# First full single-core kernel for a post-LN layer: rotary state-space mixer with gated RMS norm, then a top-2 expert FFN with a shared expert

A Trainium2 kernel in raw Bass, reviewed for correctness before it was run.

## The reference

~~~python
import numpy as np
import jax
import jax.numpy as jnp
def _softmax(x, axis=-1):
    return jax.nn.softmax(x, axis=axis)
def _gelu(x):
    return jax.nn.gelu(x, approximate=True)
def _silu(x):
    return jax.nn.silu(x)
def _sigmoid(x):
    return jax.nn.sigmoid(x)
def _layernorm(x, axis=-1, eps=1e-05):
    m = jnp.mean(x, axis=axis, keepdims=True)
    v = jnp.var(x, axis=axis, keepdims=True)
    return (x - m) / jnp.sqrt(v + eps)
def _scatter_add(tgt, idx, src, axis=0):
    return tgt.at[idx].add(src)
def _segment_sum(src, seg, n):
    return jax.ops.segment_sum(src, seg, n)
kernel_name = 'mk_seq_postln_d1_jaxref_r8_65a276'
def setup_inputs(seed: int=0):
    np.random.seed(seed)
    _w = jnp.asarray
    def _L0_attn_setup():
        import jax, jax.numpy as jnp
        import numpy as np
        B_SZ, SEQ, D_MODEL = (2, 64, 128)
        EXPAND, HEAD_DIM = (2, 64)
        D_INNER = EXPAND * D_MODEL
        N_HEADS = D_INNER // HEAD_DIM
        D_STATE = 64
        EPS = 1e-06
        PROJ_DIM = 2 * D_INNER + 2 * N_HEADS * D_STATE + N_HEADS
        def _rope(x, theta):
            x0, x1 = (x[..., 0::2], x[..., 1::2])
            c, s = (jnp.cos(theta), jnp.sin(theta))
            y = jnp.stack([x0 * c - x1 * s, x0 * s + x1 * c], axis=-1)
            return y.reshape(x.shape)
        key = jax.random.key(seed)
        k = jax.random.split(key, 5)
        return {'hidden': jax.random.normal(k[0], (B_SZ, SEQ, D_MODEL), jnp.float32), 'W_in': 0.02 * jax.random.normal(k[1], (D_MODEL, PROJ_DIM), jnp.float32), 'dt_bias': 0.5 * jax.random.normal(k[2], (N_HEADS,), jnp.float32), 'A_log': 0.5 * jax.random.normal(k[3], (N_HEADS,), jnp.float32), 'norm_weight': jnp.ones((D_INNER,), jnp.float32), 'W_out': 0.02 * jax.random.normal(k[4], (D_INNER, D_MODEL), jnp.float32)}
    _L0_attn_in = _L0_attn_setup()
    def _L0_ffn_setup():
        import jax, jax.numpy as jnp
        import numpy as np
        D_MODEL = 128
        D_FF = 512
        N_EXP = 8
        TOP_K = 2
        def _gelu(x):
            return jax.nn.gelu(x, approximate=False)
        key = jax.random.key(seed)
        ks = jax.random.split(key, 12)
        s = 0.02
        return {'x': jax.random.normal(ks[0], (4, 256, D_MODEL), dtype=jnp.float32), 'shared_w1': jax.random.normal(ks[1], (D_MODEL, D_FF), dtype=jnp.float32) * s, 'shared_b1': jnp.zeros((D_FF,), jnp.float32), 'shared_w2': jax.random.normal(ks[2], (D_FF, D_MODEL), dtype=jnp.float32) * s, 'shared_b2': jnp.zeros((D_MODEL,), jnp.float32), 'router_w': jax.random.normal(ks[3], (D_MODEL, N_EXP), dtype=jnp.float32) * s, 'router_b': jnp.zeros((N_EXP,), jnp.float32), 'exp_w1': jax.random.normal(ks[4], (N_EXP, D_MODEL, D_FF), dtype=jnp.float32) * s, 'exp_b1': jnp.zeros((N_EXP, D_FF), jnp.float32), 'exp_w2': jax.random.normal(ks[5], (N_EXP, D_FF, D_MODEL), dtype=jnp.float32) * s, 'exp_b2': jnp.zeros((N_EXP, D_MODEL), jnp.float32)}
    _L0_ffn_in = _L0_ffn_setup()
    _d = {'L0_attn_hidden': _L0_attn_in['hidden'], 'L0_attn_W_in': _L0_attn_in['W_in'], 'L0_attn_dt_bias': _L0_attn_in['dt_bias'], 'L0_attn_A_log': _L0_attn_in['A_log'], 'L0_attn_norm_weight': _L0_attn_in['norm_weight'], 'L0_attn_W_out': _L0_attn_in['W_out'], 'L0_ffn_shared_w1': _L0_ffn_in['shared_w1'], 'L0_ffn_shared_b1': _L0_ffn_in['shared_b1'], 'L0_ffn_shared_w2': _L0_ffn_in['shared_w2'], 'L0_ffn_shared_b2': _L0_ffn_in['shared_b2'], 'L0_ffn_router_w': _L0_ffn_in['router_w'], 'L0_ffn_router_b': _L0_ffn_in['router_b'], 'L0_ffn_exp_w1': _L0_ffn_in['exp_w1'], 'L0_ffn_exp_b1': _L0_ffn_in['exp_b1'], 'L0_ffn_exp_w2': _L0_ffn_in['exp_w2'], 'L0_ffn_exp_b2': _L0_ffn_in['exp_b2']}
    _x0 = _d['L0_attn_hidden']
    _d['L0_attn_hidden'] = jax.random.normal(jax.random.fold_in(jax.random.key(seed), 1), (8, 256, 128), dtype=_x0.dtype)
    del _x0
    return _d
def reference(L0_attn_hidden, L0_attn_W_in, L0_attn_dt_bias, L0_attn_A_log, L0_attn_norm_weight, L0_attn_W_out, L0_ffn_shared_w1, L0_ffn_shared_b1, L0_ffn_shared_w2, L0_ffn_shared_b2, L0_ffn_router_w, L0_ffn_router_b, L0_ffn_exp_w1, L0_ffn_exp_b1, L0_ffn_exp_w2, L0_ffn_exp_b2):
    def _L0_attn_ref(hidden, W_in, dt_bias, A_log, norm_weight, W_out):
        import jax, jax.numpy as jnp
        import numpy as np
        B_SZ, SEQ, D_MODEL = (2, 64, 128)
        EXPAND, HEAD_DIM = (2, 64)
        D_INNER = EXPAND * D_MODEL
        N_HEADS = D_INNER // HEAD_DIM
        D_STATE = 64
        EPS = 1e-06
        PROJ_DIM = 2 * D_INNER + 2 * N_HEADS * D_STATE + N_HEADS
        def _rope(x, theta):
            x0, x1 = (x[..., 0::2], x[..., 1::2])
            c, s = (jnp.cos(theta), jnp.sin(theta))
            y = jnp.stack([x0 * c - x1 * s, x0 * s + x1 * c], axis=-1)
            return y.reshape(x.shape)
        b, l, _ = hidden.shape
        proj = hidden @ W_in
        hn = N_HEADS * D_STATE
        z = proj[..., :D_INNER]
        xr = proj[..., D_INNER:2 * D_INNER].reshape(b, l, N_HEADS, HEAD_DIM)
        Bm = proj[..., 2 * D_INNER:2 * D_INNER + hn].reshape(b, l, N_HEADS, D_STATE)
        Cm = proj[..., 2 * D_INNER + hn:2 * D_INNER + 2 * hn].reshape(b, l, N_HEADS, D_STATE)
        dt = jax.nn.softplus(proj[..., -N_HEADS:] + dt_bias)
        A = -jnp.exp(A_log)
        alpha = jnp.exp(dt * A)
        beta = 0.5 * dt * alpha
        gamma = 0.5 * dt
        half = D_STATE // 2
        inv_freq = 1.0 / 10000.0 ** (jnp.arange(half, dtype=jnp.float32) / half)
        theta = jnp.cumsum(dt, axis=1)[..., None] * inv_freq
        Bm = _rope(Bm, theta)
        Cm = _rope(Cm, theta)
        Bp = jnp.pad(Bm[:, :-1], ((0, 0), (1, 0), (0, 0), (0, 0)))
        xp = jnp.pad(xr[:, :-1], ((0, 0), (1, 0), (0, 0), (0, 0)))
        tl = lambda t: jnp.moveaxis(t, 1, 0)
        xs = (tl(xr), tl(Bm), tl(Cm), tl(Bp), tl(xp), tl(alpha), tl(beta), tl(gamma))
        h0 = jnp.zeros((b, N_HEADS, D_STATE, HEAD_DIM), hidden.dtype)
        def step(h, inp):
            x_t, B_t, C_t, Bprev, xprev, a, bt, g = inp
            h = a[..., None, None] * h + bt[..., None, None] * jnp.einsum('bhn,bhp->bhnp', Bprev, xprev) + g[..., None, None] * jnp.einsum('bhn,bhp->bhnp', B_t, x_t)
            y = jnp.einsum('bhn,bhnp->bhp', C_t, h)
            return (h, y)
        _, ys = jax.lax.scan(step, h0, xs)
        y = jnp.moveaxis(ys, 0, 1).reshape(b, l, D_INNER)
        y = y * jax.nn.silu(z)
        rms = jnp.sqrt(jnp.mean(y * y, axis=-1, keepdims=True) + EPS)
        y = y / rms * norm_weight
        return y @ W_out
    def _L0_ffn_ref(x, shared_w1, shared_b1, shared_w2, shared_b2, router_w, router_b, exp_w1, exp_b1, exp_w2, exp_b2):
        import jax, jax.numpy as jnp
        import numpy as np
        D_MODEL = 128
        D_FF = 512
        N_EXP = 8
        TOP_K = 2
        def _gelu(x):
            return jax.nn.gelu(x, approximate=False)
        leading = x.shape[:-1]
        d = x.shape[-1]
        xf = x.reshape(-1, d)
        T = xf.shape[0]
        h_shared = _gelu(xf @ shared_w1 + shared_b1) @ shared_w2 + shared_b2
        logits = xf @ router_w + router_b
        routing = jax.nn.softmax(logits, axis=-1)
        sel_w, sel_idx = jax.lax.top_k(routing, TOP_K)
        sel_w = sel_w / (jnp.sum(sel_w, axis=-1, keepdims=True) + 1e-09)
        combine = jnp.zeros((T, N_EXP), routing.dtype)
        combine = combine.at[jnp.arange(T)[:, None], sel_idx].add(sel_w)
        residual = jnp.zeros_like(xf)
        for e in range(N_EXP):
            h = _gelu(xf @ exp_w1[e] + exp_b1[e])
            y = h @ exp_w2[e] + exp_b2[e]
            residual = residual + combine[:, e:e + 1] * y
        out = h_shared + residual
        return out.reshape(*leading, d)
    x = L0_attn_hidden
    x = _layernorm(x + _L0_attn_ref(x, L0_attn_W_in, L0_attn_dt_bias, L0_attn_A_log, L0_attn_norm_weight, L0_attn_W_out), axis=-1)
    x = _layernorm(x + _L0_ffn_ref(x, L0_ffn_shared_w1, L0_ffn_shared_b1, L0_ffn_shared_w2, L0_ffn_shared_b2, L0_ffn_router_w, L0_ffn_router_b, L0_ffn_exp_w1, L0_ffn_exp_b1, L0_ffn_exp_w2, L0_ffn_exp_b2), axis=-1)
    return x
_drawn_inputs = setup_inputs
def setup_inputs(seed=0):
    import zlib
    import numpy as np
    out = dict(_drawn_inputs(seed))
    spreads = {'L0_attn_norm_weight': (1.0, 0.2),
     'L0_ffn_shared_b1': (0.0, 0.362),
     'L0_ffn_shared_b2': (0.0, 0.1),
     'L0_ffn_router_b': (0.0, 0.1),
     'L0_ffn_exp_b1': (0.0, 0.486),
     'L0_ffn_exp_b2': (0.0, 0.1)}
    factors = {}
    for name, (base, spread) in spreads.items():
        noise = np.random.default_rng([zlib.crc32(name.encode()), seed]).standard_normal(out[name].shape)
        drawn = base * np.exp(spread * noise) if base else spread * noise
        out[name] = jnp.asarray(drawn.astype(out[name].dtype))
    for name, factor in factors.items():
        out[name] = (out[name] * factor).astype(out[name].dtype)
    return out
~~~

## The kernel

A first version; none has passed the check yet.

The kernel computes the whole layer on one core with hand-placed semaphores. The recurrence becomes a masked decay-weighted attention over each 256-token sequence: the two-term input rule folds into a per-key weight `gx` and a diagonal correction `nratio`. Eight sequences run through a three-deep software pipeline (`steps`/`step`) across PE, ACT, DVE and Pool, mostly inside runtime loops. The FFN then streams nine weight sets through two slots, applies gates broadcast from DRAM, accumulates in feature-major form, and finishes with a layer norm.

~~~python
from contextlib import ExitStack
import numpy as np
import concourse.bass as bass
from concourse import mybir
ALU = mybir.AluOpType
ACT = mybir.ActivationFunctionType
F32 = mybir.dt.float32
AX_X = mybir.AxisListType.X
P = 128
NSEQ, L = 8, 256
T = NSEQ * L
NT = T // P
H, HD = 4, 64
HALF = 32
DI = H * HD
FF, NE = 512, 8
FC = FF // P
CH = 512
NCH = T // CH
Z0, X0, B0, C0, DT0 = 0, DI, 2 * DI, 3 * DI, 4 * DI
RMS_EPS, LN_EPS = 1e-6, 1e-5
MAGIC = 12582912.0
TURN = 6.283185005187988
FAR = 1e30
def build(nc, hidden, w_in, w_dt, dt_bias, a_log, norm_w, w_out, inv_freq, w1, w2,
          router_w, router_b, comb_dram, out):
    ctx = ExitStack()
    with ctx:
        def sb(name, shape, dt=F32):
            return ctx.enter_context(nc.sbuf_tensor(name, shape, dt))
        def sem(name):
            return ctx.enter_context(nc.semaphore(name))
        hid = sb("hid", [P, NT, P])
        hidT = sb("hidT", [P, T])
        win = sb("win", [P, 4 * DI + H])
        wdt = sb("wdt", [P, P])
        wout = sb("wout", [P, 2, P])
        vecs = sb("vecs", [P, 16])
        half = sb("half", [P, 4])
        epsr = sb("epsr", [P, 2])
        epsl = sb("epsl", [P, 4])
        rw = sb("rw", [P, NE])
        rb = sb("rb", [P, NE])
        ident = sb("ident", [P, P])
        sel = sb("sel", [P, H, P])
        ones = sb("ones", [P, L])
        dt = sb("dt", [P, T])
        cum = sb("cum", [P, T])
        cosT = sb("cosT", [P, T])
        sinT = sb("sinT", [P, T])
        sc1 = sb("sc1", [P, T])
        sc2 = sb("sc2", [P, T])
        cumK = sb("cumK", [P, NT, H])
        dtK = sb("dtK", [P, NT, H])
        gK = sb("gK", [P, NT, H])
        gx = sb("gx", [P, NT, H])
        nratio = sb("nratio", [P, NT, H])
        hTb = sb("hTb", [P, L])
        th = sb("th", [P, 2, DI])
        szr = sb("szr", [P, 4, DI])
        xs = sb("xs", [P, 4, DI])
        U = sb("U", [P, 4, L])
        V = sb("V", [P, 4, L])
        R = sb("R", [P, 4, L])
        Bm = sb("Bm", [P, H, 2, L])
        D = sb("D", [P, H, 3, P])
        E = sb("E", [P, H, 3, P])
        DI0 = sb("DI0", [P, 2, H, P])
        Pm = sb("Pm", [P, H, 3, P])
        yg = sb("yg", [P, 2, DI])
        sq = sb("sq", [P, DI])
        ssq = sb("ssq", [P, 2])
        rms = sb("rms", [P, 2])
        yT = sb("yT", [P, 2, 2, P])
        x1p = sb("x1p", [P, 2, P])
        st = sb("st", [P, 2, 6])
        mv = sb("mv", [P, 2, 2])
        rstd = sb("rstd", [P, 2])
        x1 = sb("x1", [P, 2, P])
        x1Tb = sb("x1Tb", [P, L])
        x1T = sb("x1T", [P, T])
        logits = sb("logits", [P, NT, NE])
        rt = sb("rt", [P, 8, NT, NE])
        rs = sb("rs", [P, 8, NT])
        iota8 = sb("iota8", [P, NT, NE])
        combT = sb("combT", [P, P])
        w1r = sb("w1r", [P, 2, FF + FC + 1])
        w2r = sb("w2r", [P, 2, FC, P])
        tmp = sb("tmp", [P, 2, CH])
        fst = sb("fst", [P, 4, 6])
        fmv = sb("fmv", [P, 4, 2])
        frs = sb("frs", [P, 4])
        outb = sb("outb", [P, NT, P])
        cbc = [cosT, sinT]
        g = [sc1, sc2]
        acc = dt
        ps = ctx.enter_context(nc.psum_tensor("ps", [P, 8, 512], F32))
        Zb = ps[:, 0, :]
        BCb = ps[:, 1:3, :].rearrange("p a b -> p (a b)").rearrange("p (f t) -> p f t", t=L)
        S0b = ps[:, 3:5, :].rearrange("p a b -> p (a b)").rearrange("p (h t) -> p h t", t=L)
        S1b = ps[:, 5, :].rearrange("p (h t) -> p h t", t=P)
        Yb = ps[:, 6, :].rearrange("p (j f) -> p j f", j=2)
        Mb = ps[:, 7, :]
        dtb = ps[:, 4:8, :].rearrange("p a b -> p (a b)")
        s_hid = [sem(f"s_hid{q}") for q in range(4)]
        s_w = sem("s_w")
        s_vec = sem("s_vec")
        s_rw = sem("s_rw")
        s_cst = sem("s_cst")
        s_id = sem("s_id")
        s_hT = sem("s_hT")
        s_hTc = sem("s_hTc")
        s_dtp = sem("s_dtp")
        s_abs = sem("s_abs")
        s_A = sem("s_A")
        s_Aneg = sem("s_Aneg")
        s_wo = sem("s_wo")
        s_mx = sem("s_mx")
        s_dt = sem("s_dt")
        s_gs = sem("s_gs")
        s_cum = sem("s_cum")
        s_tab = sem("s_tab")
        s_absr = sem("s_absr")
        s_cos = sem("s_cos")
        s_sin = sem("s_sin")
        s_tk = sem("s_tk")
        s_tkc = sem("s_tkc")
        s_rat = sem("s_rat")
        s_hTb = sem("s_hTb")
        s_zx = sem("s_zx")
        s_th = sem("s_th")
        s_xs = sem("s_xs")
        s_sz = sem("s_sz")
        s_bc = sem("s_bc")
        s_uv = sem("s_uv")
        s_rope = sem("s_rope")
        s_bm = sem("s_bm")
        s_cb = sem("s_cb")
        s_D = sem("s_D")
        s_Dm = sem("s_Dm")
        s_di = sem("s_di")
        s_E = sem("s_E")
        s_Em = sem("s_Em")
        s_S = sem("s_S")
        s_P = sem("s_P")
        s_pv = sem("s_pv")
        s_yg = sem("s_yg")
        s_ssq = sem("s_ssq")
        s_rm = sem("s_rm")
        s_yT = sem("s_yT")
        s_yTc = sem("s_yTc")
        s_o = sem("s_o")
        s_x1p = sem("s_x1p")
        s_st = sem("s_st")
        s_mv = sem("s_mv")
        s_rstd = sem("s_rstd")
        s_x1 = sem("s_x1")
        s_x1T = sem("s_x1T")
        s_x1Tb = sem("s_x1Tb")
        s_x1Tc = sem("s_x1Tc")
        s_lg = sem("s_lg")
        s_lgc = sem("s_lgc")
        s_rt = sem("s_rt")
        s_rte = sem("s_rte")
        s_cT = sem("s_cT")
        s_cTc = sem("s_cTc")
        s_cd = sem("s_cd")
        s_cbc = [sem(f"s_cbc{q}") for q in range(2)]
        s_we = [sem(f"s_we{q}") for q in range(2)]
        s_h = sem("s_h")
        s_g = sem("s_g")
        s_O = sem("s_O")
        s_ob = sem("s_ob")
        s_acc = sem("s_acc")
        s_ft = sem("s_ft")
        s_fst = sem("s_fst")
        s_fmv = sem("s_fmv")
        s_frs = sem("s_frs")
        s_fin = sem("s_fin")
        s_out = sem("s_out")
        block = ctx.enter_context(nc.Block())
        NVEC = 8
        @block.sync
        def _(sp):
            hv = hidden.rearrange("(n p) d -> p n d", p=P)
            for q in range(4):
                sp.dma_start(hid[:, 4 * q:4 * q + 4, :], hv[:, 4 * q:4 * q + 4, :]).then_inc(s_hid[q], 16)
            def load_expert(e, slot):
                sp.dma_start(w1r[:, slot, :], w1[e]).then_inc(s_we[slot], 16)
                sp.dma_start(w2r[:, slot, :, :], w2[e].rearrange("(c p) d -> p c d", p=P)).then_inc(s_we[slot], 16)
            def load_combine(e, slot):
                src = comb_dram.rearrange("(n e) t -> e n t", e=NE)[e]
                sp.dma_start(cbc[slot][:, :].rearrange("p (n t) -> p n t", t=P),
                             src[None, :, :].broadcast_to([P, NT, P])).then_inc(s_cbc[slot], 16)
            load_expert(0, 0)
            load_expert(1, 1)
            sp.wait_ge(s_cTc, 1)
            sp.dma_start(comb_dram, combT[:, :]).then_inc(s_cd, 16)
            sp.wait_ge(s_cd, 16)
            load_combine(0, 0)
            load_combine(1, 1)
            with sp.Fori(1, NE // 2) as k:
                for slot in range(2):
                    sp.wait_ge(s_acc, 8 * k + 4 * slot - 4)
                    load_expert(2 * k + slot, slot)
                    load_combine(2 * k + slot, slot)
            sp.wait_ge(s_acc, 4 * (NE - 1))
            load_expert(NE, 0)
            ov = out.rearrange("(n p) d -> p n d", p=P)
            for c in range(NCH):
                sp.wait_ge(s_fin, 4 * (c + 1))
                sp.dma_start(ov[:, 4 * c:4 * c + 4, :], outb[:, 4 * c:4 * c + 4, :]).then_inc(s_out, 16)
            sp.wait_ge(s_out, 16 * NCH)
        @block.gpsimd
        def _(pool):
            gp = nc.gpsimd
            gp.memset(ident[:, :], 0.0).then_inc(s_cst, 1)
            gp.memset(sel[:, :, :], 0.0).then_inc(s_cst, 1)
            pool.wait_ge(s_cst, 2)
            gp.affine_select(out=ident[:, :], in_=ident[:, :], compare_op=ALU.not_equal, fill=1.0,
                             base=0, pattern=[[-1, P]], channel_multiplier=1).then_inc(s_id, 1)
            gp.affine_select(out=sel[:, :, :], in_=sel[:, :, :], compare_op=ALU.not_equal, fill=1.0,
                             base=0, pattern=[[-HALF, H], [0, P]], channel_multiplier=1).then_inc(s_id, 1)
            gp.memset(ones[:, :], 1.0).then_inc(s_cst, 1)
            gp.memset(half[:, :], -0.5).then_inc(s_cst, 1)
            gp.memset(epsr[:, :], RMS_EPS).then_inc(s_cst, 1)
            gp.memset(epsl[:, :], LN_EPS).then_inc(s_cst, 1)
            gp.memset(Bm[:, :, :, :], 0.0).then_inc(s_cst, 1)
            gp.iota(iota8[:, :, :], pattern=[[0, NT], [1, NE]], base=0, channel_multiplier=0,
                    allow_small_or_imprecise_dtypes=True).then_inc(s_cst, 1)
            pool.wait_ge(s_dt, 4)
            gp.tensor_copy(sc1[:, T - 1:T], dt[:, T - 1:T]).then_inc(s_gs, 1)
            gp.tensor_tensor(sc1[:, 0:T - 1], dt[:, 0:T - 1], dt[:, 1:T], ALU.add).then_inc(s_gs, 1)
            def rotate(b):
                pool.wait_ge(s_uv, 2 * b + 2)
                if not isinstance(b, int) or b > 0:
                    pool.wait_ge(s_S, b)
                    pool.wait_ge(s_bm, 4 * b)
                gp.tensor_tensor(R[:, 0::2, :], U[:, 0::2, :], V[:, 1::2, :], ALU.subtract).then_inc(s_rope, 1)
                gp.tensor_tensor(R[:, 1::2, :], V[:, 0::2, :], U[:, 1::2, :], ALU.add).then_inc(s_rope, 1)
            def distances(b):
                for j in range(2):
                    if j == 1:
                        pool.wait_ge(s_D, 2 * b + 2)
                    elif not isinstance(b, int) or b > 0:
                        pool.wait_ge(s_Em, 2 * b)
                    else:
                        pool.wait_ge(s_rat, 5)
                    gp.tensor_tensor(DI0[:, j, :, :], ident[:, :].rearrange("p (o t) -> p o t", o=1).broadcast_to([P, H, P]),
                                     nratio[:, bass.ds(2 * b + j, 1), :].rearrange("p o h -> p h o").broadcast_to([P, H, P]),
                                     ALU.mult).then_inc(s_di, 1)
                for j in range(2):
                    gp.affine_select(out=D[:, :, 2 * j, :], in_=D[:, :, 2 * j, :], compare_op=ALU.is_ge,
                                     fill=FAR, base=0, pattern=[[0, H], [1, P]],
                                     channel_multiplier=-1).then_inc(s_Dm, 1)
            def diagonal(b):
                pool.wait_ge(s_E, 4 * b + 4)
                pool.wait_ge(s_di, 2 * b + 2)
                for j in range(2):
                    gp.tensor_tensor(E[:, :, 2 * j, :], E[:, :, 2 * j, :], DI0[:, j, :, :],
                                     ALU.subtract).then_inc(s_Em, 1)
            def rms_rows(b):
                pool.wait_ge(s_ssq, 2 * b + 2)
                if not isinstance(b, int) or b > 0:
                    pool.wait_ge(s_x1p, 2 * b)
                gp.tensor_tensor(rms[:, :], ssq[:, :], epsr[:, :], ALU.add).then_inc(s_rm, 1)
                pool.wait_ge(s_rm, 2 * b + 1)
                gp.tensor_tensor(rms[:, :], rms[:, :], half[:, 0:2], ALU.pow).then_inc(s_rm, 1)
            def ln_rows(b):
                pool.wait_ge(s_mv, 2 * b + 2)
                if not isinstance(b, int) or b > 0:
                    pool.wait_ge(s_x1, 2 * b)
                gp.tensor_tensor(rstd[:, :], mv[:, :, 1], epsl[:, 0:2], ALU.add).then_inc(s_rstd, 1)
                pool.wait_ge(s_rstd, 2 * b + 1)
                gp.tensor_tensor(rstd[:, :], rstd[:, :], half[:, 0:2], ALU.pow).then_inc(s_rstd, 1)
            def step(k, now=True, nxt=True, last=True):
                if last:
                    rms_rows(k - 1)
                if now:
                    distances(k)
                if last:
                    ln_rows(k - 1)
                if now:
                    diagonal(k)
                if nxt:
                    rotate(k + 1)
            steps(pool, step)
            for c in range(NCH):
                pool.wait_ge(s_fmv, 4 * c + 4)
                if c > 0:
                    pool.wait_ge(s_fin, 4 * c)
                gp.tensor_tensor(frs[:, :], fmv[:, :, 1], epsl[:, :], ALU.add).then_inc(s_frs, 1)
                pool.wait_ge(s_frs, 2 * c + 1)
                gp.tensor_tensor(frs[:, :], frs[:, :], half[:, :], ALU.pow).then_inc(s_frs, 1)
        @block.scalar
        def _(act):
            ac = nc.scalar
            act.dma_start(wdt[:, :], w_dt).then_inc(s_w, 16)
            act.dma_start(win[:, :], w_in).then_inc(s_w, 16)
            act.dma_start(vecs[:, 0:1], dt_bias).then_inc(s_vec, 16)
            act.dma_start(vecs[:, 1:2], inv_freq).then_inc(s_vec, 16)
            act.dma_start(vecs[:, 2:6], a_log).then_inc(s_vec, 16)
            act.dma_start(vecs[:, 6:8], norm_w).then_inc(s_vec, 16)
            act.dma_start(wout[:, :, :], w_out.rearrange("(c p) d -> p c d", p=P)).then_inc(s_vec, 16)
            act.dma_start(rw[:, :], router_w).then_inc(s_rw, 16)
            act.dma_start(rb[:, :], router_b).then_inc(s_rw, 16)
            act.wait_ge(s_vec, 80)
            ac.activation(vecs[:, 8:12], vecs[:, 2:6], ACT.Exp).then_inc(s_A, 1)
            act.wait_ge(s_dtp, 4)
            ac.activation(sc1[:, :], dtb, ACT.Abs, bias=vecs[:, 0:1]).then_inc(s_abs, 1)
            act.wait_ge(s_abs, 1)
            ac.activation(sc2[:, :], sc1[:, :], ACT.Exp, scale=-1.0).then_inc(s_abs, 1)
            act.wait_ge(s_abs, 2)
            for q in range(4):
                ac.activation(sc2[:, q * 512:(q + 1) * 512], sc2[:, q * 512:(q + 1) * 512], ACT.Ln,
                              bias=1.0).then_inc(s_abs, 1)
            act.wait_ge(s_tab, 3)
            ac.activation(sinT[:, :], sc2[:, :], ACT.Sin, scale=-TURN).then_inc(s_sin, 1)
            ac.activation(cosT[:, :], sc2[:, :], ACT.Abs).then_inc(s_absr, 1)
            act.wait_ge(s_absr, 1)
            act.wait_ge(s_Aneg, 2)
            ac.activation(cosT[:, :], cosT[:, :], ACT.Sin, scale=-TURN, bias=vecs[:, 12:13]).then_inc(s_cos, 1)
            def next_tile(b):
                if not isinstance(b, int) or b > 0:
                    act.wait_ge(s_zx, 2 * b)
                    act.wait_ge(s_bc, b)
                ac.copy(hTb[:, :], hidT[:, bass.ts(b, L)]).then_inc(s_hTb, 1)
            def gate(b):
                for j in range(2):
                    act.wait_ge(s_zx, 2 * b + j + 1)
                    if not isinstance(b, int) or b > 0:
                        act.wait_ge(s_sz, 2 * b + j - 1)
                    ac.activation(th[:, j, :], Zb[:, 0:DI], ACT.Tanh, scale=0.5).then_inc(s_th, 1)
            def mask(b):
                act.wait_ge(s_rope, 2 * b + 2)
                if not isinstance(b, int) or b > 0:
                    act.wait_ge(s_S, b)
                else:
                    act.wait_ge(s_cst, 7)
                for h in range(H):
                    rows = slice(HALF * h, HALF * h + HALF)
                    ac.copy(Bm[rows, h, :, :], R[rows, 0:2, :]).then_inc(s_bm, 1)
            def exponentials(b):
                act.wait_ge(s_Dm, 2 * b + 2)
                if not isinstance(b, int) or b > 0:
                    act.wait_ge(s_P, 2 * b)
                for h in range(H):
                    ac.activation(E[:, h, :, :], D[:, h, :, :], ACT.Exp, scale=vecs[:, 2 + h:3 + h]).then_inc(s_E, 1)
            def squares(b):
                act.wait_ge(s_yg, b + 1)
                if not isinstance(b, int) or b > 0:
                    act.wait_ge(s_rm, 2 * b)
                for j in range(2):
                    ac.activation(sq[:, :], yg[:, j, :], ACT.Square, scale=DI ** -0.5, accum_out=ssq[:, j:j + 1]).then_inc(s_ssq, 1)
                    act.wait_ge(s_ssq, 2 * b + j + 1)
            def copy_yT(b):
                act.wait_ge(s_yT, b + 1)
                ac.copy(yT[:, :, :, :].rearrange("p j c t -> p (j c t)"), Mb).then_inc(s_yTc, 1)
            def copy_x1T(b):
                act.wait_ge(s_x1T, b + 1)
                ac.copy(x1Tb[:, :], Mb[:, 0:L]).then_inc(s_x1Tb, 1)
                act.wait_ge(s_x1Tb, b + 1)
                ac.copy(x1T[:, bass.ts(b, L)], x1Tb[:, :]).then_inc(s_x1Tc, 1)
            def step(k, now=True, nxt=True, last=True):
                if last:
                    squares(k - 1)
                    copy_yT(k - 1)
                if nxt:
                    next_tile(k + 1)
                    gate(k + 1)
                if now:
                    exponentials(k)
                if last:
                    copy_x1T(k - 1)
                if nxt:
                    mask(k + 1)
            steps(act, step)
            act.wait_ge(s_rt, 7)
            ac.activation(rt[:, 2, :, :], rt[:, 1, :, :], ACT.Exp).then_inc(s_rte, 1)
            def gelu(u, slot, par):
                for f in range(FC):
                    act.wait_ge(s_h, 4 * u + f + 1)
                    ac.activation(g[par][:, f * CH:(f + 1) * CH], ps[:, f, :], ACT.Gelu,
                                  bias=w1r[:, slot, FF + f:FF + f + 1]).then_inc(s_g, 1)
            with act.Fori(0, NE // 2) as k:
                for j in range(8):
                    gelu(8 * k + j, j // 4, j % 2)
            for j in range(4):
                gelu(4 * NE + j, 0, j % 2)
        @block.vector
        def _(dve):
            v = nc.vector
            for q in range(4):
                dve.wait_ge(s_hT, q + 1)
                v.tensor_copy(hidT[:, 512 * q:512 * q + 512], ps[:, q, :]).then_inc(s_hTc, 1)
            dve.wait_ge(s_vec, 80)
            dve.wait_ge(s_A, 1)
            v.tensor_scalar(vecs[:, 2:6], vecs[:, 8:12], -1.0, None, ALU.mult).then_inc(s_Aneg, 1)
            v.memset(vecs[:, 12:13], float(np.pi / 2)).then_inc(s_Aneg, 1)
            for c in range(2):
                v.tensor_scalar(wout[:, c, :], wout[:, c, :], vecs[:, 6 + c:7 + c], None, ALU.mult).then_inc(s_wo, 1)
            dve.wait_ge(s_abs, 1)
            v.tensor_scalar(dt[:, :], dtb, vecs[:, 0:1], 0.0, ALU.add, ALU.max).then_inc(s_mx, 1)
            dve.wait_ge(s_mx, 1)
            for q in range(4):
                dve.wait_ge(s_abs, 3 + q)
                w = slice(q * 512, (q + 1) * 512)
                v.tensor_tensor(dt[:, w], dt[:, w], sc2[:, w], ALU.add).then_inc(s_dt, 1)
            dve.wait_ge(s_cst, 3)
            for b in range(NSEQ):
                dve.wait_ge(s_dt, b // 2 + 1)
                w = slice(b * L, (b + 1) * L)
                v.tensor_tensor_scan(cum[:, w], ones[:, :], dt[:, w], 0.0, ALU.mult, ALU.add).then_inc(s_cum, 1)
            dve.wait_ge(s_cum, NSEQ)
            v.tensor_scalar(sinT[:, :], cum[:, :], vecs[:, 1:2], float(1 / (2 * np.pi)), ALU.mult, ALU.mult).then_inc(s_tab, 1)
            dve.wait_ge(s_tab, 1)
            v.tensor_scalar(cosT[:, :], sinT[:, :], MAGIC, None, ALU.add).then_inc(s_tab, 1)
            dve.wait_ge(s_tab, 2)
            v.scalar_tensor_tensor(out=sc2[:, :], in0=cosT[:, :], scalar=MAGIC, in1=sinT[:, :],
                                   op0=ALU.subtract, op1=ALU.subtract).then_inc(s_tab, 1)
            for n, dst in enumerate((cumK, dtK, gK)):
                for q in range(4):
                    dve.wait_ge(s_tk, 4 * n + q + 1)
                    v.tensor_copy(dst[:, 4 * q:4 * q + 4, :],
                                  ps[:, q, :].rearrange("p (n h i) -> p n h i", h=H, i=HALF)[:, :, :, 0]).then_inc(s_tkc, 1)
            dve.wait_ge(s_tkc, 12)
            v.tensor_scalar(gK[:, :, :], gK[:, :, :], 1e-30, None, ALU.max).then_inc(s_rat, 1)
            dve.wait_ge(s_rat, 1)
            v.tensor_scalar(gx[:, :, :], gK[:, :, :], 0.25, None, ALU.mult).then_inc(s_rat, 1)
            v.reciprocal(nratio[:, :, :], gK[:, :, :]).then_inc(s_rat, 1)
            dve.wait_ge(s_rat, 3)
            v.tensor_tensor(nratio[:, :, :], nratio[:, :, :], dtK[:, :, :], ALU.mult).then_inc(s_rat, 1)
            dve.wait_ge(s_rat, 4)
            v.tensor_scalar(nratio[:, :, :], nratio[:, :, :], -1.0, 1.0, ALU.mult, ALU.add).then_inc(s_rat, 1)
            def bcast(ap, n):
                return ap.rearrange("p o h -> p h o").broadcast_to([P, H, n])
            def gate(b):
                ring = 2 * (b % 2)
                for j in range(2):
                    dve.wait_ge(s_th, 2 * b + j + 1)
                    if not isinstance(b, int) or b > 1:
                        dve.wait_ge(s_pv, b - 1)
                        dve.wait_ge(s_yg, b - 1)
                    v.tensor_tensor(xs[:, bass.ds(ring + j, 1), :].rearrange("p o (h d) -> p (o h) d", h=H),
                                    Zb[:, DI:2 * DI].rearrange("p (h d) -> p h d", h=H),
                                    bcast(gx[:, bass.ds(2 * b + j, 1), :], HD), ALU.mult).then_inc(s_xs, 1)
                    v.scalar_tensor_tensor(out=szr[:, bass.ds(ring + j, 1), :].rearrange("p o d -> p (o d)"),
                                           in0=th[:, j, :], scalar=1.0,
                                           in1=Zb[:, 0:DI], op0=ALU.add, op1=ALU.mult).then_inc(s_sz, 1)
            def turn(b):
                dve.wait_ge(s_bc, b + 1)
                if not isinstance(b, int) or b > 0:
                    dve.wait_ge(s_rope, 2 * b)
                else:
                    dve.wait_ge(s_cos, 1)
                    dve.wait_ge(s_sin, 1)
                for tab, dst in ((cosT, U), (sinT, V)):
                    v.tensor_tensor(dst[:, :, :], BCb, tab[:, bass.ts(b, L)].rearrange("p (o t) -> p o t", o=1)
                                    .broadcast_to([P, 4, L]), ALU.mult).then_inc(s_uv, 1)
            def distances(b):
                dve.wait_ge(s_cb, b + 1)
                if not isinstance(b, int) or b > 0:
                    dve.wait_ge(s_E, 4 * b)
                v.tensor_tensor(D[:, :, 0:2, :].rearrange("p h a t -> p h (a t)"), BCb, bcast(cumK[:, bass.ds(2 * b, 1), :], L),
                                ALU.subtract).then_inc(s_D, 1)
                v.tensor_tensor(D[:, :, 2, :], BCb[:, :, P:L], bcast(cumK[:, bass.ds(2 * b + 1, 1), :], P),
                                ALU.subtract).then_inc(s_D, 1)
            def weigh(b):
                dve.wait_ge(s_S, b + 1)
                dve.wait_ge(s_Em, 2 * b + 2)
                if not isinstance(b, int) or b > 0:
                    dve.wait_ge(s_pv, b)
                v.tensor_tensor(Pm[:, :, 0:2, :].rearrange("p h a t -> p h (a t)"), S0b,
                                E[:, :, 0:2, :].rearrange("p h a t -> p h (a t)"), ALU.mult).then_inc(s_P, 1)
                v.tensor_tensor(Pm[:, :, 2, :], S1b, E[:, :, 2, :], ALU.mult).then_inc(s_P, 1)
            def gated(b):
                dve.wait_ge(s_pv, b + 1)
                dve.wait_ge(s_sz, 2 * b + 2)
                if not isinstance(b, int) or b > 0:
                    dve.wait_ge(s_yT, b)
                    dve.wait_ge(s_ssq, 2 * b)
                v.tensor_tensor(yg[:, :, :], Yb, szr[:, bass.ds(2 * (b % 2), 2), :], ALU.mult).then_inc(s_yg, 1)
            def norm(b):
                dve.wait_ge(s_o, b + 1)
                dve.wait_ge(s_rm, 2 * b + 2)
                for j in range(2):
                    v.scalar_tensor_tensor(out=x1p[:, j, :], in0=Mb[:, j * P:(j + 1) * P], scalar=rms[:, j:j + 1],
                                           in1=hid[:, bass.ds(2 * b + j, 1), :].rearrange("p o d -> p (o d)"),
                                           op0=ALU.mult, op1=ALU.add).then_inc(s_x1p, 1)
                for j in range(2):
                    dve.wait_ge(s_x1p, 2 * b + j + 1)
                    v.bn_stats(st[:, j, :], x1p[:, j, :]).then_inc(s_st, 1)
                for j in range(2):
                    dve.wait_ge(s_rw, 32)
                    dve.wait_ge(s_st, 2 * b + j + 1)
                    v.bn_aggr(mv[:, j, :], st[:, j, :]).then_inc(s_mv, 1)
            def norm_out(b):
                dve.wait_ge(s_rstd, 2 * b + 2)
                if not isinstance(b, int) or b > 0:
                    dve.wait_ge(s_x1T, b)
                for j in range(2):
                    v.tensor_scalar(x1[:, j, :], x1p[:, j, :], mv[:, j, 0:1], rstd[:, j:j + 1],
                                    ALU.subtract, ALU.mult).then_inc(s_x1, 1)
            def keep_logits(b):
                dve.wait_ge(s_lg, b + 1)
                v.tensor_tensor(logits[:, bass.ds(2 * b, 2), :], Mb[:, L:L + 2 * NE].rearrange("p (j e) -> p j e", j=2),
                                rb[:, :].rearrange("p (o e) -> p o e", o=1).broadcast_to([P, 2, NE]),
                                ALU.add).then_inc(s_lgc, 1)
            def step(k, now=True, nxt=True, last=True):
                if now:
                    distances(k)
                if nxt:
                    gate(k + 1)
                if last:
                    norm(k - 1)
                if now:
                    weigh(k)
                if last:
                    norm_out(k - 1)
                if nxt:
                    turn(k + 1)
                if last:
                    keep_logits(k - 1)
                if now:
                    gated(k)
            dve.wait_ge(s_rw, 32)
            steps(dve, step)
            n = [0]
            def did(ins):
                n[0] += 1
                ins.then_inc(s_rt, 1)
            def rowb(i):
                return rs[:, i, :].rearrange("p (n o) -> p n o", o=1).broadcast_to([P, NT, NE])
            dve.wait_ge(s_lgc, NSEQ)
            dve.wait_ge(s_cst, 8)
            v.tensor_reduce(rs[:, 0, :], logits[:, :, :], AX_X, ALU.max).then_inc(s_rt, 1)
            dve.wait_ge(s_rt, 1)
            v.tensor_tensor(rt[:, 1, :, :], logits[:, :, :], rowb(0), ALU.subtract).then_inc(s_rt, 1)
            dve.wait_ge(s_rt, 2)
            v.tensor_scalar(rt[:, 3, :, :], iota8[:, :, :], float(NE), None, ALU.subtract).then_inc(s_rt, 1)
            v.tensor_scalar(rt[:, 4, :, :], rt[:, 1, :, :], 0.0, None, ALU.is_equal).then_inc(s_rt, 1)
            dve.wait_ge(s_rt, 4)
            v.tensor_tensor(rt[:, 5, :, :], rt[:, 4, :, :], rt[:, 3, :, :], ALU.mult).then_inc(s_rt, 1)
            dve.wait_ge(s_rt, 5)
            v.tensor_reduce(rs[:, 1, :], rt[:, 5, :, :], AX_X, ALU.min).then_inc(s_rt, 1)
            dve.wait_ge(s_rt, 6)
            v.tensor_tensor(rt[:, 4, :, :], rt[:, 3, :, :], rowb(1), ALU.is_equal).then_inc(s_rt, 1)
            dve.wait_ge(s_rt, 7)
            v.scalar_tensor_tensor(out=rt[:, 5, :, :], in0=rt[:, 4, :, :], scalar=-3e38, in1=rt[:, 1, :, :],
                                   op0=ALU.mult, op1=ALU.add).then_inc(s_rt, 1)
            dve.wait_ge(s_rt, 8)
            v.tensor_reduce(rs[:, 2, :], rt[:, 5, :, :], AX_X, ALU.max).then_inc(s_rt, 1)
            dve.wait_ge(s_rt, 9)
            v.tensor_tensor(rt[:, 6, :, :], rt[:, 5, :, :], rowb(2), ALU.is_equal).then_inc(s_rt, 1)
            dve.wait_ge(s_rt, 10)
            v.tensor_tensor(rt[:, 6, :, :], rt[:, 6, :, :], rt[:, 3, :, :], ALU.mult).then_inc(s_rt, 1)
            dve.wait_ge(s_rt, 11)
            v.tensor_reduce(rs[:, 3, :], rt[:, 6, :, :], AX_X, ALU.min).then_inc(s_rt, 1)
            dve.wait_ge(s_rt, 12)
            v.tensor_tensor(rt[:, 6, :, :], rt[:, 3, :, :], rowb(3), ALU.is_equal).then_inc(s_rt, 1)
            dve.wait_ge(s_rt, 13)
            v.tensor_tensor(rt[:, 4, :, :], rt[:, 4, :, :], rt[:, 6, :, :], ALU.add).then_inc(s_rt, 1)
            dve.wait_ge(s_rte, 1)
            v.tensor_reduce(rs[:, 4, :], rt[:, 2, :, :], AX_X, ALU.add).then_inc(s_rt, 1)
            dve.wait_ge(s_rt, 15)
            v.reciprocal(rs[:, 5, :], rs[:, 4, :]).then_inc(s_rt, 1)
            v.tensor_tensor(rt[:, 4, :, :], rt[:, 4, :, :], rt[:, 2, :, :], ALU.mult).then_inc(s_rt, 1)
            dve.wait_ge(s_rt, 17)
            v.tensor_tensor(rt[:, 4, :, :], rt[:, 4, :, :], rowb(5), ALU.mult).then_inc(s_rt, 1)
            dve.wait_ge(s_rt, 18)
            v.tensor_reduce(rs[:, 6, :], rt[:, 4, :, :], AX_X, ALU.add).then_inc(s_rt, 1)
            dve.wait_ge(s_rt, 19)
            v.tensor_scalar(rs[:, 6, :], rs[:, 6, :], 1e-9, None, ALU.add).then_inc(s_rt, 1)
            dve.wait_ge(s_rt, 20)
            v.reciprocal(rs[:, 7, :], rs[:, 6, :]).then_inc(s_rt, 1)
            dve.wait_ge(s_rt, 21)
            v.tensor_tensor(rt[:, 7, :, :], rt[:, 4, :, :], rowb(7), ALU.mult).then_inc(s_rt, 1)
            dve.wait_ge(s_cT, 1)
            v.tensor_copy(combT[:, :], ps[:, 6, 0:P]).then_inc(s_cTc, 1)
            dve.wait_ge(s_x1Tc, NSEQ)
            v.tensor_copy(acc[:, :], x1T[:, :]).then_inc(s_ob, 2)
            dve.wait_ge(s_ob, 2)
            def add_unit(u, k, slot, c, first):
                w = slice(c * CH, (c + 1) * CH)
                if c == 0:
                    dve.wait_ge(s_cbc[slot], 16 * k + 16)
                dve.wait_ge(s_O, u + 1)
                v.scalar_tensor_tensor(out=tmp[:, c % 2, :], in0=ps[:, 4 + c % 2, :], scalar=w1r[:, slot, FF + FC:FF + FC + 1],
                                       in1=cbc[slot][:, w], op0=ALU.add, op1=ALU.mult).then_inc(s_ob, 1)
                dve.wait_ge(s_ob, u + 3)
                v.tensor_tensor(acc[:, w], acc[:, w], tmp[:, c % 2, :], ALU.add).then_inc(s_acc, 1)
            with dve.Fori(0, NE // 2) as k:
                for j in range(8):
                    add_unit(8 * k + j, k, j // 4, j % 4, False)
            def finish(c):
                for q in range(4):
                    dve.wait_ge(s_ft, c + 1)
                    v.bn_stats(fst[:, q, :], ps[:, 6 + c % 2, q * P:(q + 1) * P]).then_inc(s_fst, 1)
                for q in range(4):
                    dve.wait_ge(s_fst, 4 * c + q + 1)
                    v.bn_aggr(fmv[:, q, :], fst[:, q, :]).then_inc(s_fmv, 1)
                dve.wait_ge(s_frs, 2 * c + 2)
                for q in range(4):
                    v.tensor_scalar(outb[:, 4 * c + q, :], ps[:, 6 + c % 2, q * P:(q + 1) * P], fmv[:, q, 0:1],
                                    frs[:, q:q + 1], ALU.subtract, ALU.mult).then_inc(s_fin, 1)
            for c in range(NCH):
                w = slice(c * CH, (c + 1) * CH)
                u = 4 * NE + c
                dve.wait_ge(s_O, u + 1)
                v.scalar_tensor_tensor(out=acc[:, w], in0=ps[:, 4 + c % 2, :], scalar=w1r[:, 0, FF + FC:FF + FC + 1],
                                       in1=acc[:, w], op0=ALU.add, op1=ALU.add).then_inc(s_acc, 1)
                if c > 0:
                    finish(c - 1)
            finish(NCH - 1)
        @block.tensor
        def _(pe):
            te = nc.tensor
            pe.wait_ge(s_id, 1)
            for q in range(4):
                pe.wait_ge(s_hid[q], 16)
                for j in range(4):
                    m = te.transpose(ps[:, q, j * P:(j + 1) * P], hid[:, 4 * q + j, :], ident[:, :])
                m.then_inc(s_hT, 1)
            pe.wait_ge(s_w, 32)
            for q in range(4):
                pe.wait_ge(s_hTc, q + 1)
                te.matmul(ps[:, 4 + q, :], wdt[:, :], hidT[:, 512 * q:512 * q + 512], start=True,
                          stop=True).then_inc(s_dtp, 1)
            for n, src in enumerate((cum, dt, sc1)):
                if n == 0:
                    pe.wait_ge(s_cum, NSEQ)
                if n == 2:
                    pe.wait_ge(s_gs, 2)
                for q in range(4):
                    if n > 0:
                        pe.wait_ge(s_tkc, 4 * (n - 1) + q + 1)
                    for j in range(4):
                        t0 = (4 * q + j) * P
                        m = te.transpose(ps[:, q, j * P:(j + 1) * P], src[:, t0:t0 + P], ident[:, :])
                    m.then_inc(s_tk, 1)
            def spread(b):
                pe.wait_ge(s_uv, 2 * b + 2)
                for h in range(H):
                    m = te.matmul(BCb[:, h, :], sel[:, h, :], cum[:, bass.ts(b, L)], start=True, stop=True)
                m.then_inc(s_cb, 1)
            def scores(b):
                pe.wait_ge(s_bm, 4 * b + 4)
                pe.wait_ge(s_rope, 2 * b + 2)
                if not isinstance(b, int) or b > 0:
                    pe.wait_ge(s_P, 2 * b)
                for h in range(H):
                    for e in range(2):
                        te.matmul(S0b[:, h, :], Bm[:, h, e, 0:P], R[:, 2 + e, :], start=(e == 0), stop=(e == 1))
                for h in range(H):
                    for e in range(2):
                        m = te.matmul(S1b[:, h, :], Bm[:, h, e, P:L], R[:, 2 + e, P:L], start=(e == 0), stop=(e == 1))
                m.then_inc(s_S, 1)
            def project_zx(b):
                pe.wait_ge(s_hTb, b + 1)
                for j in range(2):
                    if not isinstance(b, int) or b > 0 or j > 0:
                        pe.wait_ge(s_sz, 2 * b + j)
                    te.matmul(Zb, hTb[:, j * P:(j + 1) * P], win[:, Z0:B0], start=True, stop=True).then_inc(s_zx, 1)
            def project_bc(b):
                if not isinstance(b, int) or b > 0:
                    pe.wait_ge(s_D, 2 * b)
                for n, c0 in enumerate((B0, B0 + 1, C0, C0 + 1)):
                    m = te.matmul(BCb[:, n, :], win[:, c0:c0 + DI - 1:2], hTb[:, :], start=True, stop=True)
                m.then_inc(s_bc, 1)
            def values(b):
                pe.wait_ge(s_P, 2 * b + 2)
                pe.wait_ge(s_xs, 2 * b + 2)
                if not isinstance(b, int) or b > 0:
                    pe.wait_ge(s_yg, b)
                ring = 2 * (b % 2)
                for h in range(H):
                    f = slice(h * HD, (h + 1) * HD)
                    x0 = xs[:, bass.ds(ring, 1), f].rearrange("p o d -> p (o d)")
                    x1_ = xs[:, bass.ds(ring + 1, 1), f].rearrange("p o d -> p (o d)")
                    te.matmul(Yb[:, 0, f], Pm[:, h, 0, :], x0, start=True, stop=True)
                    te.matmul(Yb[:, 1, f], Pm[:, h, 1, :], x0, start=True, stop=False)
                    m = te.matmul(Yb[:, 1, f], Pm[:, h, 2, :], x1_, start=False, stop=True)
                m.then_inc(s_pv, 1)
            def turn_y(b):
                pe.wait_ge(s_yg, b + 1)
                if not isinstance(b, int) or b > 0:
                    pe.wait_ge(s_lgc, b)
                for j in range(2):
                    for c in range(2):
                        n = 2 * j + c
                        m = te.transpose(Mb[:, n * P:(n + 1) * P], yg[:, j, c * P:(c + 1) * P], ident[:, :])
                m.then_inc(s_yT, 1)
            def project_out(b):
                pe.wait_ge(s_yTc, b + 1)
                if isinstance(b, int) and b == 0:
                    pe.wait_ge(s_wo, 2)
                for j in range(2):
                    for c in range(2):
                        m = te.matmul(Mb[:, j * P:(j + 1) * P], yT[:, j, c, :], wout[:, c, :], start=(c == 0), stop=(c == 1))
                m.then_inc(s_o, 1)
            def turn_x1(b):
                pe.wait_ge(s_x1, 2 * b + 2)
                for j in range(2):
                    m = te.transpose(Mb[:, j * P:(j + 1) * P], x1[:, j, :], ident[:, :])
                m.then_inc(s_x1T, 1)
            def route(b):
                pe.wait_ge(s_x1Tb, b + 1)
                for j in range(2):
                    m = te.matmul(Mb[:, L + j * NE:L + (j + 1) * NE], x1Tb[:, j * P:(j + 1) * P], rw[:, :], start=True, stop=True)
                m.then_inc(s_lg, 1)
            def step(k, now=True, nxt=True, last=True):
                if last:
                    turn_y(k - 1)
                if now:
                    spread(k)
                if last:
                    project_out(k - 1)
                if nxt:
                    project_zx(k + 1)
                if now:
                    scores(k)
                if last:
                    turn_x1(k - 1)
                if nxt:
                    project_bc(k + 1)
                if last:
                    route(k - 1)
                if now:
                    values(k)
            pe.wait_ge(s_id, 2)
            pe.wait_ge(s_rw, 32)
            pe.wait_ge(s_tkc, 12)
            pe.wait_ge(s_mx, 1)
            steps(pe, step)
            pe.wait_ge(s_rt, 22)
            te.transpose(ps[:, 6, 0:P], rt[:, 7, :, :].rearrange("p n e -> p (n e)"), ident[:, :]).then_inc(s_cT, 1)
            pe.wait_ge(s_ob, 2)
            def first(u, slot, count, c, start):
                if c == 0:
                    pe.wait_ge(s_we[slot], count)
                for f in range(FC):
                    if not start:
                        pe.wait_ge(s_g, 4 * u + f - 3)
                    te.matmul(ps[:, f, :], w1r[:, slot, f * P:(f + 1) * P], x1T[:, c * CH:(c + 1) * CH],
                              start=True, stop=True).then_inc(s_h, 1)
            def second(u, slot, par):
                pe.wait_ge(s_ob, u + 1)
                for f in range(FC):
                    pe.wait_ge(s_g, 4 * u + f + 1)
                    m = te.matmul(ps[:, 4 + par, :], w2r[:, slot, f, :], g[par][:, f * CH:(f + 1) * CH],
                                  start=(f == 0), stop=(f == FC - 1))
                m.then_inc(s_O, 1)
            first(0, 0, 32, 0, True)
            with pe.Fori(0, NE // 2) as k:
                for j in range(8):
                    n = j + 1
                    first(8 * k + n, n // 4 % 2, 32 * k + 32 * (1 + n // 8), n % 4, False)
                    second(8 * k + j, j // 4, j % 2)
            def turn_out(c):
                pe.wait_ge(s_acc, 4 * NE + c + 1)
                if c >= 2:
                    pe.wait_ge(s_fin, 4 * (c - 1))
                for q in range(4):
                    t0 = c * CH + q * P
                    m = te.transpose(ps[:, 6 + c % 2, q * P:(q + 1) * P], acc[:, t0:t0 + P], ident[:, :])
                m.then_inc(s_ft, 1)
            for c in range(NCH):
                if c + 1 < NCH:
                    first(4 * NE + c + 1, 0, 0, c + 1, False)
                if c < 2:
                    pe.wait_ge(s_ob, 4 * NE + c + 1)
                else:
                    pe.wait_ge(s_acc, 4 * NE + c - 1)
                for f in range(FC):
                    pe.wait_ge(s_g, 4 * (4 * NE + c) + f + 1)
                    m = te.matmul(ps[:, 4 + c % 2, :], w2r[:, 0, f, :], g[c % 2][:, f * CH:(f + 1) * CH],
                                  start=(f == 0), stop=(f == FC - 1))
                m.then_inc(s_O, 1)
                if c > 0:
                    turn_out(c - 1)
            turn_out(NCH - 1)
def steps(engine, step):
    step(-1, now=False, last=False)
    step(0, last=False)
    with engine.Fori(1, NSEQ - 1) as k:
        step(k)
    step(NSEQ - 1, nxt=False)
    step(NSEQ, now=False, nxt=False)
def kernel(**inputs):
    import concourse.bacc as _bacc
    from concourse.bass_utils import run_bass_kernel_spmd as _run
    a = {k: np.asarray(v) for k, v in inputs.items()}
    at, ff = "L0_attn_", "L0_ffn_"
    w_in = a[at + "W_in"]
    half = np.arange(HALF, dtype=np.float32) / np.float32(HALF)
    inv = (np.float32(1.0) / np.power(np.float32(10000.0), half)).astype(np.float32)
    arrays = {
        "hidden": a[at + "hidden"].reshape(T, P),
        "w_in": w_in,
        "w_dt": np.repeat(w_in[:, DT0:DT0 + H], HALF, axis=1),
        "dt_bias": np.repeat(a[at + "dt_bias"], HALF).reshape(P, 1),
        "a_log": np.broadcast_to(a[at + "A_log"][None, :], (P, H)),
        "norm_w": a[at + "norm_weight"].reshape(2, P).T,
        "w_out": a[at + "W_out"],
        "inv_freq": np.tile(inv, H).reshape(P, 1),
        "w1": np.concatenate([
            np.concatenate([a[ff + "exp_w1"], a[ff + "shared_w1"][None]], axis=0),
            np.concatenate([a[ff + "exp_b1"], a[ff + "shared_b1"][None]], axis=0).reshape(NE + 1, FC, P).transpose(0, 2, 1),
            np.concatenate([a[ff + "exp_b2"], a[ff + "shared_b2"][None]], axis=0)[:, :, None]], axis=2),
        "w2": np.concatenate([a[ff + "exp_w2"], a[ff + "shared_w2"][None]], axis=0),
        "router_w": a[ff + "router_w"],
        "router_b": np.broadcast_to(a[ff + "router_b"][None, :], (P, NE)),
    }
    nc = _bacc.Bacc("TRN2", target_bir_lowering=False, num_devices=1)
    feed, args = {}, []
    for name, x in arrays.items():
        x = np.ascontiguousarray(x)
        feed[f"in_{name}"] = x
        args.append(nc.dram_tensor(f"in_{name}", x.shape, mybir.dt.from_np(x.dtype), kind="ExternalInput").ap())
    comb = nc.dram_tensor("comb_dram", (NT * NE, P), F32, kind="Internal").ap()
    out = nc.dram_tensor("out_0", (T, P), F32, kind="ExternalOutput").ap()
    build(nc, *args, comb, out)
    r = _run(nc, [feed], core_ids=[0])
    return r.results[0]["out_0"].reshape(NSEQ, L, P)
~~~

## The check

The check is the build for the chip, then a run in the instruction-level simulator with its race detector on. The run must end, and the outputs must be finite and agree with the reference within bounds. The ways it can end:

A. it passes
B. a data race: two accesses to the same memory (SBUF, PSUM or DRAM) that nothing orders, a PSUM bank conflict among them
C. a semaphore race: a wait that different increments can meet, or an increment or clear that is not ordered with a wait and can change what the wait sees
D. deadlock or hang: instructions wait on each other for ever, whether the build finds the cycle, the simulator stops, or the run times out
E. NaN or inf turns up in an output or on the way
F. wrong values: finite, but they differ from the reference by more than the check allows
G. a read of memory that was never written or still holds another tile's data, or an access out of bounds
H. the build refuses the kernel: no space, an operand or instruction that the hardware rules do not allow, or a check of the builder such as low-precision accumulation
I. the chip stops the program with an error

## The review, before the run

**Algebra.** For s<t the weight is 0.5(dt_s+dt_{s+1})·exp(A(cum_t−cum_s)), and at s=t it is 0.5·dt_t. `gx` = 0.25·gK with `szr` = 2·silu gives the 0.5. Subtracting `nratio` = 1−dt/gK on the diagonal leaves dt/gK. The neighbour sum that crosses a sequence end touches only a diagonal, so it cancels. Sine arguments are at most 0.5·`TURN`, below π. `FAR` times A stays finite and its exp is 0. The routing mask uses −3e38, so no inf appears.

**Space.** SBUF totals about 170 KiB per partition against roughly 208 usable. All eight PSUM banks are taken, and no matmul output exceeds one bank.

**Pipeline banks.**
- Bank 0: the next Z matmul waits `s_sz`. DVE reads x before z, and ACT's tanh precedes both through `s_th`.
- Banks 1–2: `spread` waits `s_uv` 2b+2, and `project_bc` waits `s_D` 2b.
- Banks 3–5: `scores` waits `s_P` 2b. The first use after `dtb` is covered by `s_mx` and `s_tkc`.
- Bank 6: `values` waits `s_yg` b.
- Bank 7 passes through yT, project, x1T and logits, closed by `s_yTc`, `s_x1`, `s_x1Tb` and `s_lgc`.
- Accumulating pairs are adjacent in issue order, so a later start flag never cuts an open group.

**Pipeline SBUF.** `xs`/`szr` have four slots, two per sequence. Reuse at b waits `s_pv` and `s_yg` ≥ b−1, which is sequence b−2. `hTb`, `Bm`, `R`, `U`, `V`, `D`, `E`, `DI0`, `Pm`, `yg` and `rms` each have a matching wait. In-place Pool and ACT work waits on its own count.

**Deadlock.** Walking steps −1, 0, 1, 7 and 8 in the four program orders finds no cycle. The tight chain in step k is `scores(k)` → `weigh(k)` → `norm_out(k-1)` → `turn_x1(k-1)`. It needs `s_Em` 2k+2, which Pool supplies after `ln_rows(k-1)`. That needs only `norm(k-1)`, which DVE issues before `weigh(k)`.

**FFN counts.**
- SP reloads a slot at `s_acc` ≥ 8k+4·slot−4, exactly the units of the expert being evicted.
- `s_we[0]` ends at 160, and PE's last demand (k=3, n=8) is 96+64=160.
- `s_ob` starts at 2, so `second(u)` waiting u+1 means unit u−2 is drained. DVE waits u+3 for its own `tmp`.
- `first(u)` waits 4u+f−3, the previous unit's gelu on that bank.
- In the tail, `s_acc` 4·NE+c−1 and `s_fin` 4(c−1) free banks 4/5 and 6/7.

**Doubtful places.**
- Least trust: `if isinstance(b, int) and b == 0: pe.wait_ge(s_wo, 2)` is never emitted. `project_out(0)` runs in the runtime loop at k=1, where b is not an int. The scaled `wout` is still ordered: DVE issues both multiplies before the `s_mx` instruction, and PE waits `s_mx` 1 and `s_tkc` 12 before `steps`. This relies on in-order completion on DVE, as does freeing bank 0 on `s_sz` alone.
- `epsr`, `half` and `ident` reach Pool's later reads only transitively. ACT's `s_cst` 7 and PE's `s_id` 1 close that.
- `then_inc(s_ob, 2)` is the only compute increment other than 1. The Trainium skill's overview page states compute semaphores step by 1, so a builder could object.
- `xs[:, bass.ds(ring, 1), f].rearrange("p o d -> p (o d)")` merges a size-one dimension whose stride (256) does not match the 64-wide slice. It is harmless if size-one dimensions are ignored.
- The runtime `b % 2`, Pool `pow` and the many runtime wait values also depend on builder support.
- Top-2 could flip on a near tie, but all arithmetic is fp32.

Every count and address worked through closes. What remains is mostly builder acceptance.

A 0.57, B 0.12, C 0.03, D 0.04, E 0.02, F 0.07, G 0.02, H 0.12, I 0.01

Forecast: A

## The result

The version passed the check.

## Why

The check passed: the build accepted the kernel, the race detector raised nothing, and the outputs stayed within bounds. No earlier try and no run with a part left out is shown. Every slip named below is therefore read from the code and not run.

**Scaled `wout`.** The guard `if isinstance(b, int) and b == 0:` never emits its wait. `project_out(0)` is first called inside the runtime loop, where `b` is `k-1` and no Python int. The order comes from elsewhere. DVE issues both multiplies before the instruction that raises `s_mx`, and PE runs `pe.wait_ge(s_mx, 1)` before `steps`. If the multiplies came after the `s_mx` and `s_tkc` work but before `steps`, DVE's later increments would still cover them, `s_yg` among them: PE waits for it in `turn_y(0)` before `project_out(0)`, and DVE raises it in `gated(0)`.

**Bank 0.** PE reuses it after `pe.wait_ge(s_sz, 2 * b + j)`. DVE issues the `xs` product before the `szr` product, and both follow ACT's tanh through `dve.wait_ge(s_th, 2 * b + j + 1)`. One semaphore thus covers three readers. With the two products swapped, `s_sz` would rise while the x half of the bank was still to be read.

**Bank 7.** One sequence uses it four times: yT, projection, x1T and logits. The hand-overs are `s_yTc`, `s_x1`, `s_x1Tb` and `s_lgc`. Accumulating pairs are issued back to back, so no `start` clears an open sum.

**`g` buffers.** `gelu(u)` has no wait on the earlier reader of `g[par]`. It waits for `s_h` of `first(u)`, and PE issues `first(u)` after `second(u-2)`. One more unit of look-ahead on PE would let ACT overwrite `g` too early.

**PSUM in the FFN.** `first(u)` waits `4 * u + f - 3`, which is the gelu of unit u−1 on bank f. After the copy adds 2, unit u leaves `s_ob` at u+3, so `second(u)` waiting for u+1 means unit u−2 has drained. A step of 1 in the copy would leave DVE and PE at their `wait_ge(s_ob, 2)`, before unit 0, waiting for a 2 that never comes.

**Weight and gate slots.** SP waits `8 * k + 4 * slot - 4`. At k=3, slot 0, that is 20, so experts 0 to 4 are finished and expert 4 may be replaced. Slot 0 takes five loads of 32, ending at 160, and PE's last demand is `32 * 3 + 32 * 2` = 160. No refill starts before the earlier fill was fully consumed, so two fills never mix on one semaphore.

**Gates through DRAM.** `sp.wait_ge(s_cd, 16)` orders the store before the broadcast loads. The loads land in `cosT` and `sinT`, whose last reader, `turn`, precedes the top-2 work on DVE that leads to `s_cTc`.

**Numerics.** For s<t the weight is 0.5(dt_s+dt_{s+1}) times the decay. On the diagonal, 1−`nratio` is dt/gK, and with `gx` = 0.25·gK and `szr` = 2·silu it gives 0.5·dt. The neighbour sum across a sequence end meets only the diagonal, where it cancels. `FAR` masks before the exponential, so its argument goes far negative and E becomes 0.

The run does not show how large the errors were, how close any top-2 choice came to a tie, or how much the detector leans on program order within one engine. It does show that it accepted `wout` and bank 0, where such order is needed.

## On a chip

A run on a chip is not shown. The Trainium skill's page "ScalarE: Activation LUTs" gives exp and sqrt results that are not fp32-exact, so the tables could shift values slightly from the reference's and flip a near-tied top-2 choice. The `wout` and bank 0 orderings also need DVE to complete in program order, which the simulator pass supports and no chip run here shows.

## The review in hindsight

The forecast was right. The deciding step was following many of the reuses to a concrete count: `s_acc` against slot eviction, `s_we[0]` ending at 160, and the offset of 2 in `s_ob`.

It also handled the most suspicious line well. It saw that the `s_wo` wait is never emitted and then looked for another path, finding `s_mx`, instead of calling a race.

There are at least three real gaps. The review never treats reuse of `g` (`sc1`/`sc2`), which has no wait of its own and rests on PE issuing `first(u)` after `second(u-2)`. It also says nothing of the DRAM round trip through `comb_dram` or of loading gates over `cosT` and `sinT`. All three hold, but "Every count and address worked through closes" covers less than it seems to.

The 0.12 on a refused build came from `then_inc(s_ob, 2)`, the size-one `rearrange`, `pow` on Pool and runtime wait values. The build accepted all of them.

## What to carry to other kernels

When a wait is emitted under a Python test such as `isinstance(b, int)`, check which trips are runtime values; if the wait vanishes, look for another semaphore that covers the write before calling it a race. Where a buffer has no wait of its own, find the engine whose program order frees it, check that its instructions also complete in that order, and note how much look-ahead that allows. For ring slots fed by DMA, show that the earlier fill was fully consumed before the next one starts, since the Trainium skill's page "DMA: Bandwidth & Descriptors" warns that two transfers in flight on one semaphore can meet a wait early.
